# A change to a kernel

A Trainium2 kernel in raw Bass. Each change is traced through the code before it is run; then its result is given, and at the end why.

## The inputs

From the reference program:

~~~python
kernel_name = 'mk_seq_postln_d2_jaxref_r4_7ae0bc'
~~~

The reference program's inputs, by name, type and shape:

~~~text
L0_attn_x: float32 [2, 1024, 512]
L0_attn_cos: float32 [1024, 32]
L0_attn_sin: float32 [1024, 32]
L0_attn_Wq: float32 [512, 512]
L0_attn_Wk: float32 [512, 512]
L0_attn_Wv: float32 [512, 512]
L0_attn_Wo: float32 [512, 512]
L0_ffn_gate_up_packed: int32 [2816, 64]
L0_ffn_gate_up_scales: float16 [4, 2816]
L0_ffn_down_packed: int32 [512, 176]
L0_ffn_down_scales: float16 [11, 512]
L1_attn_Wq: float32 [32, 512]
L1_attn_Wk: float32 [32, 512]
L1_attn_Wog: float32 [512, 512]
L1_attn_Wig: float32 [512, 512]
L1_attn_Wo: float32 [512, 512]
L1_attn_g_norm_w: float32 [512]
L1_ffn_router_weight: float32 [512]
L1_ffn_router_bias: float32 [1]
L1_ffn_w1: float32 [512, 2048]
L1_ffn_b1: float32 [2048]
L1_ffn_w2: float32 [2048, 512]
L1_ffn_b2: float32 [512]
~~~

## The kernel

This version passes the check below. Parts that the changes do not touch are left out, as marked.

~~~python
from contextlib import ExitStack
import concourse.bass as bass
from concourse import mybir
F32 = mybir.dt.float32
F32R = mybir.dt.float32r
F16 = mybir.dt.float16
I32 = mybir.dt.int32
U16 = mybir.dt.uint16
ALU = mybir.AluOpType
ACT = mybir.ActivationFunctionType
AX = mybir.AxisListType
ds = bass.ds
P = 128
NB = 2
T = 1024
C = 512
KC = C // P
BLK = 512
TB = BLK // P
NBLK = NB * T // BLK
# ... lines 21 to 23 left out
LN_EPS = 1e-5
I_FF = 1408
IT = I_FF // P
# ... lines 27 to 30 left out
def three_products(pe, out, lh, ll, rh, rl, first, last):
    pe.matmul(out, lh, rh, start=first, stop=False)
    pe.matmul(out, ll, rh, start=False, stop=False)
    return pe.matmul(out, lh, rl, start=False, stop=last)
def layer_norm_block(dve, n, r, st, mv, var, rstd, filler, s_r, s_st, s_ag, s_var, s_rstd, s_out):
    for t in range(TB):
        dve.wait_ge(s_r, TB * n + t + 1)
        dve.bn_stats(st[:, t, :], r[:, t, :]).then_inc(s_st, 1)
    dve.wait_ge(s_st, TB * n + TB)
    dve.memset(filler[:, :], 0.0)
    for t in range(TB):
        dve.bn_aggr(mv[:, t, :], st[:, t, :]).then_inc(s_ag, 1)
    dve.wait_ge(s_ag, TB * n + TB)
    dve.tensor_scalar(var[:, :], mv[:, :, 1], LN_EPS, None, ALU.add).then_inc(s_var, 1)
    dve.wait_ge(s_rstd, n + 1)
    for t in range(TB):
        dve.tensor_scalar(r[:, t, :], r[:, t, :], mv[:, t, 0:1], rstd[:, t:t + 1], ALU.subtract,
                          ALU.mult).then_inc(s_out, 1)
# ... lines 49 to 53 left out
class Constants:
    def __init__(self, nc, ctx):
        def sb(name, shape, dt=F32):
            return ctx.enter_context(nc.sbuf_tensor(name, shape, dt))
        self.ident = sb("ident", [P, P])
        self.ones = sb("ones", [P, P])
        self.before = sb("before", [P, P])
# ... lines 61 to 64 left out
        self.minus_half = sb("minus_half", [P, TB])
# ... lines 66 to 95 left out
class Carried:
    def __init__(self, nc, ctx):
# ... lines 98 to 100 left out
        ctx.enter_context(nc.sbuf_tensor("arena", [P, size // 4], F32))
        put = self.put
# ... lines 103 to 110 left out
    def put(self, name, shape, at, dt=F32):
        return self.nc.alloc_sbuf_tensor_at(name, shape, dt, offset=self.at + int(at * 1024))
def linear_attention(nc, x_in, xT, wT, gu_packed, gu_scales, dn_packed, carried, const):
    ctx, sems = ExitStack(), []
    ctx.callback(clear_semaphores, nc, sems)
    with ctx:
        def sb(name, shape, dt=F32):
            return ctx.enter_context(nc.sbuf_tensor(name, shape, dt))
        def sem(name):
            sems.append(nc.alloc_semaphore(name))
            return sems[-1]
        put = carried.put
        x, xt_hi, xt_lo, xt_raw = carried.x, carried.xt_hi, carried.xt_lo, carried.xt_raw
        gu_val, dn_val, gu_scale, shift = carried.gu_val, carried.dn_val, carried.gu_scale, carried.shift
        WK, WV, WQ, WO = range(4)
        NT = T // P
        at_of_w = [(108, 116), (124, 132), (140, 160), (168, 176)]
        w_hi = [put(f"a_w_hi{i}", [P, KC, C], at_of_w[i][0], F32R) for i in range(4)]
        w_lo = [put(f"a_w_lo{i}", [P, KC, C], at_of_w[i][1], F32R) for i in range(4)]
        w_raw = [put(f"a_w_raw{i}", [P, KC, C], at_of_w[i][1]) for i in range(4)]
# ... lines 131 to 149 left out
        ps = ctx.enter_context(nc.psum_tensor("ps_attn", [P, 8, 512], F32))
# ... lines 151 to 155 left out
        s_w = [sem(f"a_{name}_loaded") for name in ("wq", "wo")]
        s_wh = [sem(f"a_w_hi_done{i}") for i in range(4)]
        s_wl = [sem(f"a_w_lo_done{i}") for i in range(4)]
        s_xt = [sem(f"a_xt_loaded{n}") for n in range(NBLK)]
        s_xth = sem("a_xt_hi_done")
        s_xtl = sem("a_xt_lo_done")
# ... lines 162 to 186 left out
        s_y = sem("a_out_projected")
# ... lines 188 to 190 left out
        s_out = sem("a_rows_ready")
# ... lines 192 to 204 left out
        def _(sp):
# ... lines 206 to 220 left out
            def rows_of(n, tiles, s):
                first, last = TB * n + tiles[0], TB * n + tiles[-1] + 1
# ... lines 223 to 257 left out
        def _(act):
            def x_high(n):
                act.wait_ge(s_xt[n], 16)
                if n >= 2:
                    act.wait_ge(s_q, KC * (n - 1))
                cols = slice(P, BLK) if n == 0 else slice(0, BLK)
                act.activation(xt_hi[n % 2][:, :, cols], xt_raw[n % 2][:, :, cols], ACT.Copy).then_inc(s_xth, 1)
# ... lines 265 to 352 left out
        def _(dve):
# ... lines 354 to 359 left out
            def x_low(n):
                dve.wait_ge(s_xth, n + 1)
                cols = slice(P, BLK) if n == 0 else slice(0, BLK)
                dve.tensor_tensor(xt_lo[n % 2][:, :, cols], xt_raw[n % 2][:, :, cols], xt_hi[n % 2][:, :, cols].bitcast(F32),
                                  ALU.subtract).then_inc(s_xtl, 1)
# ... lines 365 to 539 left out
        def _(pe):
# ... lines 541 to 604 left out
            def project_out(b, t):
                i = NT * b + t
                pe.wait_ge(s_wl[WO], 1)
                pe.wait_ge(s_atl, i + 1)
                if t < 2:
                    pe.wait_ge(s_kv, b + 1)
                else:
                    pe.wait_ge(s_r, i - 1)
                for c in range(KC):
                    ins = three_products(pe, ps[:, YP + t % 2, :], at_hi[t % 2][:, c, :], at_lo[t % 2][:, c, :],
                                         w_hi[WO][:, c, :], w_lo[WO][:, c, :], c == 0, c == KC - 1)
                ins.then_inc(s_y, 1)
# ... lines 617 to 666 left out
class FinishRows:
    def __init__(self, nc, x, y, junk, const, sb, sem):
        self.x, self.y, self.junk, self.const = x, y, junk, const
# ... lines 670 to 677 left out
        self.s_ye = sem("y_copied")
# ... lines 679 to 686 left out
        self.s_out = sem("fx_out_ready")
# ... lines 688 to 712 left out
    def variance(self, dve, b):
        dve.wait_ge(self.s_st, TB * b + TB)
        dve.memset(self.filler[:, :], 0.0)
        for t in range(TB):
            dve.bn_aggr(self.mv[:, t, :], self.st[:, t, :]).then_inc(self.s_ag, 1)
        dve.wait_ge(self.s_ag, TB * b + TB)
        dve.tensor_scalar(self.var[:, :], self.mv[:, :, 1], LN_EPS, None, ALU.add).then_inc(self.s_var, 1)
# ... lines 720 to 729 left out
DK = 32
DOWN = 2
GLA_EPS = 1e-5
D_FF = 2048
FT = D_FF // P
TOP = T // 2
NT8 = T // P
def feed_forward_to_end(nc, carried, dn_packed, dn_scales, wqkT, wogT, wigT, woT, norm_w, router_w, router_b, x3, score,
# ... lines 738 to 740 left out
    with ctx:
        def sb(name, shape, dt=F32):
            return ctx.enter_context(nc.sbuf_tensor(name, shape, dt))
        def sem(name):
            sems.append(nc.alloc_semaphore(name))
            return sems[-1]
        WQK, WIG, WOG, WO = range(4)
        NW = 4
        REP = P // DK
        w_cols = [P, C, C, C]
        put = carried.put
        x, xt_hi, xt_lo = carried.x, carried.xt_hi, carried.xt_lo
        gu_val, dn_val, gu_scale, shift = carried.gu_val, carried.dn_val, carried.gu_scale, carried.shift
        HS = 3
# ... lines 755 to 760 left out
        f_lo = [put(f"fh_lo{i}", [P, BLK], 178 + 2 * i, F32R) for i in range(HS)]
        nib = [put(f"nib{i}", [P, C], 48 + 2 * i, I32) for i in range(IT - DN_SLOTS)]
        scale = [put(f"scale{i}", [P, C], 184 + i, F16) for i in range(2)]
        scale_hi = [put(f"scale_hi{i}", [P, C], 198 + i, F16) for i in range(2)]
# ... lines 765 to 771 stand in the diff
        o_lo = put("o_lo", [P, KC, BLK], 140, F32R)
        o_f = put("o_f", [P, KC, BLK], 160)
        p_hi = put("p_hi", [P, KC, BLK], 168, F32R)
        p_lo = put("p_lo", [P, KC, BLK], 176, F32R)
# ... lines 776 to 789 left out
        sg = [put(f"gsg{i}", [P, BLK], at_) for i, at_ in enumerate((186, 84, 102, 184))]
# ... lines 791 to 810 left out
        W1, W2 = 0, 1
        chunks = [(W1, 0), (W1, 1)]
        for i in range(D_FF // 256):
            chunks += [(W2, i)] + ([(W1, i + 2)] if i + 2 < D_FF // 256 else [])
        NCH = len(chunks)
# ... lines 816 to 818 left out
        m_hi = [put(f"mw_hi{n}", chunk_shape[chunks[n][0]], chunk_at[n], F32R) for n in range(NCH)]
        m_lo = [put(f"mw_lo{n}", chunk_shape[chunks[n][0]], chunk_at[n] + 4, F32R) for n in range(NCH)]
# ... lines 821 to 824 left out
        xsel = [put(f"xsel{b}", [P, TB, C], 16 * b) for b in range(NB)]
        mxt_hi = put("mxt_hi", [P, KC, BLK], 132, F32R)
        mxt_lo = put("mxt_lo", [P, KC, BLK], 140, F32R)
        h_hi = [put(f"mh_hi{i}", [P, BLK], at_, F32R) for i, at_ in enumerate((188, 190, 102))]
        h_lo = [put(f"mh_lo{i}", [P, BLK], 194 + 2 * i, F32R) for i in range(HS)]
# ... lines 830 to 835 left out
        sel = [sb(f"sel{b}", [P, TB, 2]) for b in range(NB)]
        m_st = put("mst", [P, TB, 6], 150)
        m_mv = put("mmv", [P, TB, 2], 150 + 1 / 8)
        m_var = put("mvar", [P, TB], 150 + 2 / 8)
        m_rstd = put("mrstd", [P, TB], 150 + 3 / 8)
# ... lines 841 to 844 left out
        m_filler = sb("mfiller", [P, 1])
        ps = ctx.enter_context(nc.psum_tensor("ps_gla", [P, 8, 512], F32))
        G, Y, F, A, O, S, OT = 0, 2, 3, 4, 5, 6, 7
        D_COL = 128
        MY, H = 0, 4
        FY, FG = 0, 4
        s_nw = sem("norm_w_loaded")
        s_w = [sem(f"gw_loaded{i}") for i in range(NW)]
        s_fold = sem("norm_w_folded")
        s_wh = sem("gw_hi_done")
        s_wl = sem("gw_lo_done")
# ... lines 856 to 858 left out
        s_xtl = sem("bxt_lo_done")
# ... lines 860 to 874 left out
        s_ftt = sem("features_transposed")
# ... lines 876 to 884 left out
        s_o = sem("o_done")
# ... lines 886 to 892 left out
        s_sg = sem("gsilu_done")
# ... lines 894 to 899 stand in the diff
        s_r = sem("gresidual_added")
# ... lines 901 to 904 left out
        s_out = sem("gx_out_ready")
# ... lines 906 to 935 left out
        s_dn = sem("down_added")
# ... lines 937 to 956 left out
        m_hh = sem("mh_hi_done")
        m_hl = sem("mh_lo_done")
        m_y = sem("my_added")
        m_yt = sem("my_tile_whole")
        m_b2 = sem("b2_weighted")
        m_r = sem("mresidual_added")
        s_mst = sem("mstats_done")
        m_ag = sem("maggregated")
        m_vr = sem("mvar_ready")
        m_rs = sem("mrstd_ready")
        m_out = sem("mx_out_ready")
# ... lines 968 to 972 left out
        rows = FinishRows(nc, x, y_sb, f_junk, const, sb, sem)
        block = ctx.enter_context(nc.Block())
        LAST = NBLK - 1
        T_AT = 8
        FRONT_X, FRONT_QK, FRONT_TOK, FRONT_SUMS = 2, 4, 5, 7
# ... lines 978 to 981 left out
        def unit(b, j, part):
            return 2 * (IT * b + j) + part
# ... lines 984 to 987 left out
        def gate_bank(n, m):
            return Y if n == 0 and m == 2 else G + m % 2
# ... lines 990 to 1000 stand in the diff
            return w.rearrange("p a (k n) -> p (a k) n", n=256) if chunks[n][0] == W1 else w
# ... lines 1002 to 1009 left out
        def _(sp):
# ... lines 1011 to 1021 left out
            sp.dma_start(w_raw[WQK][:, :, 0:2 * DK], wqkT).then_inc(s_w[WQK], 16)
            sp.dma_start(w_raw[WQK][:, :, 2 * DK:P], wqkT).then_inc(s_w[WQK], 16)
            sp.dma_start(nw[:, :], norm_w).then_inc(s_nw, 16)
            sp.dma_start(rb_sb[:, :], router_b.to_broadcast([P, 1])).then_inc(s_rw, 16)
            sp.dma_start(b1_sb[:, :], b1).then_inc(m_b1, 16)
            for j in range(2, IT):
                down_scale(j)
            sp.wait_ge(s_gu, KC * (unit(LAST, 3, 0) + 1))
# ... lines 1030 to 1038 stand in the diff
                    sp.wait_ge(s_sto[1], 16 * TB)
                    sp.wait_ge(s_dot, TB * 2)
                elif n == 2:
# ... lines 1042 to 1081 left out
        def _(act):
# ... lines 1083 to 1085 left out
            def x_high(k, c):
                act.wait_ge(s_tp, KC * (k - 1) + c + 1)
                act.activation(xt_hi[k % 2][:, c, :], ps[:, x_bank(k, c), :], ACT.Copy).then_inc(s_xth, 1)
# ... lines 1089 to 1121 left out
            def softplus(n):
# ... lines 1123 to 1126 left out
                act.activation(soft[:, :, :, :], kx[:, :, :].unsqueeze(2).to_broadcast([P, TB, REP, DK]), ACT.Ln, bias=1.0).then_inc(s_sp, 1)
            def decays(n):
                act.wait_ge(s_sum, n + 1)
                act.wait_ge(s_s, TB * n)
# ... lines 1131 to 1143 stand in the diff
                act.wait_ge(s_s, i + 1)
                if i:
                    act.wait_ge(s_o, i)
                act.activation(s_parts[t % 2][:, :], state[t % 2][:, :], ACT.Copy).then_inc(s_sh, 1)
            def take_o(n, t):
                i = TB * n + t
# ... lines 1150 to 1155 stand in the diff
                act.wait_ge(s_ot, i + 1)
                act.wait_ge(s_pl, KC * n)
# ... lines 1158 to 1166 left out
            def silu(n, m):
                k = KC * n + m
                act.wait_ge(s_go, k + 1)
                if m == 0:
                    act.wait_ge(s_pl, KC * n)
                    act.wait_ge(s_ss, TB * n + TB)
                elif m == 2:
                    act.wait_ge(s_o, TB * n + TB)
                elif m == 3:
                    act.wait_ge(s_ott, TB * n + TB)
                    act.wait_ge(s_ss, TB * n + TB)
                act.activation(sg[m][:, :], ps[:, gate_bank(n, m), :], ACT.Silu).then_inc(s_sg, 1)
# ... lines 1179 to 1203 left out
            def pair_weights(b):
                act.wait_ge(s_sc, 2 * b + 2)
                tiles = slice(NT8 * b, NT8 * (b + 1))
# ... lines 1207 to 1214 left out
            for b in range(NBLK):
                for j in range(IT):
# ... lines 1217 to 1242 left out
                    if b and j == 3:
                        rows.squares(act, b - 1, range(TB))
# ... lines 1245 to 1263 stand in the diff
                        square_o(n, t - 1)
                    if n == 0 and t == 0:
                        rows.squares(act, LAST, range(TB))
                        act.wait_ge(rows.s_ss, TB * NBLK)
# ... lines 1268 to 1283 left out
                silu(n, 1)
                p_high(n, 1)
                if n == 0:
# ... lines 1287 to 1297 stand in the diff
            upper_half(2)
# ... lines 1299 to 1322 left out
        def _(dve):
            def x_low(k, c):
                dve.wait_ge(s_xth, KC * (k - 1) + c + 1)
                dve.tensor_tensor(xt_lo[k % 2][:, c, :], ps[:, x_bank(k, c), :], xt_hi[k % 2][:, c, :].bitcast(F32), ALU.subtract).then_inc(s_xtl, 1)
# ... lines 1327 to 1363 left out
            def softmax_and_sigmoid(n):
# ... lines 1365 to 1371 left out
                dve.tensor_scalar(kx[:, :, :], kx[:, :, :], 1.0, None, ALU.add).then_inc(s_k1, 1)
# ... lines 1373 to 1375 left out
                dve.tensor_reduce(q_sum[:, :], qx[:, :, :], AX.X, ALU.add).then_inc(s_qn, 1)
                dve.wait_ge(s_qn, 3 * n + 1)
# ... lines 1378 to 1396 stand in the diff
                q = q_parts[t % 2]
                for a in (1, 3):
                    part = slice(a * DK, (a + 1) * DK)
                    ins = dve.tensor_tensor(q[part, :], ps[part, F, 2 * P:3 * P], q[part, :].bitcast(F32), ALU.subtract)
                ins.then_inc(s_ql, 1)
            def mask(n, t):
                i = TB * n + t
# ... lines 1404 to 1409 stand in the diff
                dve.wait_ge(s_su, i + 1)
# ... lines 1411 to 1424 left out
            def o_low(n, t):
                i = TB * n + t
                dve.wait_ge(s_oh, i + 1)
                dve.tensor_tensor(o_lo[:, :, t * P:(t + 1) * P], ps[:, OT, :].rearrange("p (m n) -> p m n", m=KC),
                                  o_hi[:, :, t * P:(t + 1) * P].bitcast(F32), ALU.subtract).then_inc(s_ol, 1)
            def mean_square(n):
                dve.wait_ge(s_ss, TB * n + TB)
                dve.wait_ge(s_rms, n)
                dve.tensor_scalar(ms[:, :], ss[n % 2][:, :], 1.0 / C, GLA_EPS, ALU.mult, ALU.add).then_inc(s_ms, 1)
            def gated(n, m):
                k = KC * n + m
# ... lines 1436 to 1441 stand in the diff
                    dve.wait_ge(s_rms, n + 1)
                dve.wait_ge(s_y, i + 1)
                dve.scalar_tensor_tensor(out=x[n][:, t, :], in0=ps[:, y_bank(n, t), :], scalar=rms[n % 2][:, t:t + 1], in1=x[n][:, t, :],
                                         op0=ALU.mult, op1=ALU.add).then_inc(s_r, 1)
                dve.wait_ge(s_r, i + 1)
                dve.memset(filler[:, :], 0.0)
                dve.bn_stats(st[:, t, :], x[n][:, t, :]).then_inc(s_st, 1)
            def variance(n):
                dve.wait_ge(s_st, TB * n + TB)
                dve.memset(filler[:, :], 0.0)
                for t in range(TB):
                    dve.bn_aggr(mv[:, t, :], st[:, t, :]).then_inc(s_ag, 1)
                dve.wait_ge(s_ag, TB * n + TB)
                dve.tensor_scalar(var[:, :], mv[:, :, 1], LN_EPS, None, ALU.add).then_inc(s_var, 1)
# ... lines 1456 to 1460 left out
            def router(n):
                dve.wait_ge(s_out, TB * n + TB)
                dve.wait_ge(s_sc, n)
                if n == 0:
                    dve.wait_ge(s_rw, 32)
                    dve.wait_ge(rows.s_r, TB * NBLK)
                elif n == 2:
                    dve.wait_ge(s_cnt, 3 * NT8 - 1)
                for t in range(TB):
                    dve.wait_ge(s_dot, TB * n + t)
                    dve.tensor_tensor_reduce(out=router_junk[:, :], in0=x[n][:, t, :], in1=rw_sb[:, :], scale=1.0, scalar=0.0,
                                             op0=ALU.mult, op1=ALU.add, accum_out=dot[:, t:t + 1]).then_inc(s_dot, 1)
                dve.wait_ge(s_dot, TB * n + TB)
                dve.tensor_scalar(score[:, TB + TB * n:TB + TB * (n + 1)], dot[:, :], rb_sb[:, 0:1], None, ALU.add).then_inc(s_sc, 1)
            def lower_half(n):
                dve.wait_ge(m_wh, n + 1)
                dve.tensor_tensor(m_lo[n][:, :, :], raw(n), m_hi[n][:, :, :].bitcast(F32), ALU.subtract).then_inc(m_wl, 1)
            def diagonals(b):
                tiles = slice(NT8 * b, NT8 * (b + 1))
# ... lines 1480 to 1487 left out
            def rank(b, t):
# ... lines 1489 to 1532 left out
            def selected_residual(b):
# ... lines 1534 to 1536 left out
                for t in range(TB):
                    dve.wait_ge(m_b2, 2 * TB * b + t + 1)
                    dve.scalar_tensor_tensor(out=xsel[b][:, t, :], in0=b2_sb[:, :], scalar=sel[b][:, t, 1:2], in1=xsel[b][:, t, :],
                                             op0=ALU.mult, op1=ALU.add).then_inc(m_b2, 1)
            def add_outputs(b):
                for t in range(TB):
                    dve.wait_ge(m_yt, TB * b + t + 1)
# ... lines 1544 to 1549 stand in the diff
                    groups(b, j, 0)
                    xn = transposes_at(b, j)
                    if xn is not None:
                        for c in range(KC):
# ... lines 1554 to 1559 stand in the diff
                        if 1 <= j < 1 + IT - DN_SLOTS:
                            nibbles(j - 1)
                    else:
# ... lines 1563 to 1568 left out
                        if j >= IT - 2:
                            for t in range(2 * (j - IT + 2), 2 * (j - IT + 2) + 2):
                                rows.normalise(dve, b - 1, t)
                    if b == 2 and j == 6:
# ... lines 1573 to 1589 stand in the diff
                        rows.mean_square(dve, LAST)
                    if n == 0 and t == 1:
                        rows.add_residual(dve, LAST, 0)
# ... lines 1593 to 1619 left out
                gated(n, 1)
# ... lines 1621 to 1644 stand in the diff
            residual(LAST, 0)
# ... lines 1646 to 1656 left out
            for t in range(NT8):
                rank(1, t)
                lower_half(6 + t)
            for n in range(6 + NT8, NCH):
# ... lines 1661 to 1676 stand in the diff
                i = TB * n + t
                pool.wait_ge(s_ol, i + 1)
                pool.wait_ge(s_p, KC * n)
                tile = slice(t * P, (t + 1) * P)
                pool.tensor_tensor(o_f[:, :, tile], o_hi[:, :, tile].bitcast(F32), o_lo[:, :, tile].bitcast(F32), ALU.add).then_inc(s_of, 1)
# ... lines 1682 to 1689 left out
            def p_low(n, m):
                pool.wait_ge(s_ph, KC * n + m + 1)
                pool.tensor_tensor(p_lo[:, m, :], sg[m][:, :], p_hi[:, m, :].bitcast(F32), ALU.subtract).then_inc(s_pl, 1)
# ... lines 1693 to 1698 left out
            def gather(b, t):
                pool.wait_ge(s_sto[2 * b], 16 * TB)
                pool.wait_ge(s_sto[2 * b + 1], 16 * TB)
                pool.indirect_dma_start(xsel[b][:, t, :], None, x3[0:NT8 * (b + 1)].rearrange("n p c -> (n p) c"),
                                        bass.IndirectOffsetOnAxis(ap=sel[b][:, t, 0:1].bitcast(I32), axis=0)).then_inc(s_sel, 16)
            def store_selected(b, t):
                pool.indirect_dma_start(out.rearrange("n p c -> (n p) c"), bass.IndirectOffsetOnAxis(ap=sel[b][:, t, 0:1].bitcast(I32), axis=0),
                                        xsel[b][:, t, :], None).then_inc(s_fin, 16)
# ... lines 1707 to 1715 stand in the diff
                        pool.wait_ge(s_row, 2 * NT8)
# ... lines 1717 to 1722 left out
                        pool.wait_ge(s_pr, 16)
# ... lines 1724 to 1742 stand in the diff
            def down_weights(j):
# ... lines 1744 to 1747 left out
                pool.tensor_tensor(dn_hi[:, j, :], dn_val[:, j % DN_SLOTS, :], scale_hi[i][:, :], ALU.mult).then_inc(s_dh, 1)
# ... lines 1749 to 1775 left out
            for n in range(NBLK):
# ... lines 1777 to 1786 left out
                p_low(n, 0)
# ... lines 1788 to 1795 stand in the diff
            pool.wait_ge(s_pr0, 16)
# ... lines 1797 to 1799 left out
            for b in range(NB):
                for j in range(FT):
                    pool.wait_ge(m_hh, FT * b + j + 1)
                    pool.wait_ge(m_y, (FT - 1) * b + max(0, j - HS + 1))
                    if j == 0:
# ... lines 1805 to 1815 stand in the diff
            def bank_left(u, c):
                if c == 0:
                    pe.wait_ge(s_g0, u)
                else:
                    pe.wait_ge(s_acc, 3 * (u - 1) + c)
# ... lines 1821 to 1838 left out
            def down_half(k, half):
                b, j = divmod(k, IT)
                if half == 0:
                    pe.wait_ge(s_hh, k + 1)
                    pe.wait_ge(s_hl, k + 1)
                    if b == 0:
                        pe.wait_ge(s_dh, j + 1)
                        pe.wait_ge(s_dl, j + 1)
                for t in range(2 * half, 2 * half + 2):
                    if j == 0 and b:
                        pe.wait_ge(rows.s_ye, TB * (b - 1) + t + 1)
                    ins = three_products(pe, ps[:, FY + t, :], f_hi[k % HS][:, t * P:(t + 1) * P], f_lo[k % HS][:, t * P:(t + 1) * P],
                                         dn_hi[:, j, :], dn_lo[:, j, :], j == 0, j == IT - 1)
                if half == 1:
# ... lines 1853 to 1865 stand in the diff
                    else:
                        pe.wait_ge(s_sg, KC * (k - NBLK - 1) - 1 + c)
                        pe.wait_ge(rows.s_out, TB * (k - NBLK + 1))
                for t in range(TB):
                    ins = pe.transpose(ps[:, x_bank(k, c), t * P:(t + 1) * P], x[k % NBLK][:, t, c * P:(c + 1) * P], const.ident[:, :])
                ins.then_inc(s_tp, 1)
# ... lines 1872 to 1902 left out
            def transpose_features(n, t):
# ... lines 1904 to 1906 left out
                pe.wait_ge(s_ql, i)
# ... lines 1908 to 1913 stand in the diff
            def update(n, t):
# ... lines 1915 to 1925 left out
            def outputs(n, t):
                i = TB * n + t
                first = n % 2 == 0 and t == 0
# ... lines 1929 to 1943 left out
            def gate_x(n, m):
                k = KC * n + m
                if n == 0:
# ... lines 1947 to 1955 stand in the diff
                elif n < LAST:
                    pe.wait_ge(s_xtl, KC * (NBLK + n) + 3 + m)
# ... lines 1958 to 1962 left out
            def gate_o(n, m):
                if m == 0:
                    pe.wait_ge(s_ol, TB * n + TB)
                    pe.wait_ge(s_wl, 3)
                for c in range(KC):
# ... lines 1968 to 1974 stand in the diff
                if n < LAST:
                    pe.wait_ge(s_r, i)
# ... lines 1977 to 1988 stand in the diff
                    pe.wait_ge(s_ol, TB * NBLK)
                    pe.wait_ge(s_ot, TB * NBLK)
                    pe.wait_ge(s_s, TB * NBLK)
                for c in range(KC):
                    if b:
                        pe.wait_ge(m_g, FT * b - KC + c + 1)
# ... lines 1995 to 1997 left out
            def up(b, j):
                if j < 4:
                    pe.wait_ge(m_xtl, KC * b + KC)
                else:
                    pe.wait_ge(m_g, FT * b + j - 3)
                n = chunks.index((W1, j // 2))
                if b == 0:
                    lower_done(pe, n)
                for c in range(KC):
                    ins = three_products(pe, ps[:, H + j % 4, :], m_hi[n][:, c, (j % 2) * P:(j % 2 + 1) * P], m_lo[n][:, c, (j % 2) * P:(j % 2 + 1) * P],
                                         mxt_hi[:, c, :], mxt_lo[:, c, :], c == 0, c == KC - 1)
                ins.then_inc(m_h1, 1)
            def down(b, j):
# ... lines 2011 to 2018 left out
                for t in range(TB):
                    if j == 0 and b:
                        pe.wait_ge(m_r, TB * (b - 1) + t + 1)
                    ins = three_products(pe, ps[:, MY + t, :], h_hi[j % HS][:, t * P:(t + 1) * P], h_lo[j % HS][:, t * P:(t + 1) * P],
                                         m_hi[n][:, j % 2, :], m_lo[n][:, j % 2, :], j == 0, j == FT - 1)
                    if j == FT - 1:
# ... lines 2025 to 2030 stand in the diff
                    pe.wait_ge(s_ot, TB * LAST)
# ... lines 2032 to 2038 left out
            for b in range(NBLK):
                for j in range(IT):
# ... lines 2041 to 2056 left out
                    if k >= 2:
                        down_half(k - 2, 0)
                        if between:
                            down_half(k - 2, 1)
# ... lines 2061 to 2076 stand in the diff
                    if n:
                        project_out(n - 1, t)
                    elif t < 3:
# ... lines 2080 to 2100 left out
                gate_o(n, 2)
                if n == 2:
# ... lines 2103 to 2119 stand in the diff
            selected_transposes(1)
            down(0, FT - 1)
            up(1, 0)
            up(1, 1)
# ... lines 2124 to 2131 stand in the diff
        return a.rearrange("(n p) c -> n p c", p=P)
    def contracted(a):
# ... lines 2134 to 2136 left out
    with ExitStack() as ctx:
        const = Constants(nc, ctx)
        score = ctx.enter_context(nc.sbuf_tensor("score", [P, TB + NB * NT8], F32))
        carried = Carried(nc, ctx)
        linear_attention(nc, tiles(x), contracted(xT), [contracted(w) for w in (wkT, wvT, wqT, woT)],
                         gu_packed.rearrange("(k w) o -> w k o", w=P // NIB), gu_scales, dn_packed, carried, const)
# ... lines 2143 to 2183 left out
~~~

## The check

Each version is built for the chip and then run in the instruction-level simulator with its race detector on. The run must end, and the outputs must be finite and agree with the reference within bounds. A version can fail by a data race, a semaphore race, a deadlock, NaN or inf, wrong values, a read of memory that it has not written, or a refusal by the build. The simulator fills memory that was never written with NaN and refuses most reads of bytes that still belong to an earlier tile.

## Change 1, to the kernel above

~~~diff
--- before.py
+++ after.py
@@ -765,7 +765,7 @@
         scale_lo = [put(f"scale_lo{i}", [P, C], 194 + i, F16) for i in range(2)]
         f_junk = put("fjunk", [P, C], 186)
         w_at = [(188, 190), (94, 86), (76, 108), (116, 124)]
-        w_raw = [put("gw_qk_raw", [P, KC, P], 192)] + [put("gw_raw", [P, KC, C], 64)] * 3
+        w_raw = [put("gw_qk_raw", [P, KC, P], 192)] + [put("gw_raw", [P, KC, C], 64)] * 2 + [put("gwo_raw", [P, KC, C], 124)]
         w_hi = [put(f"gw_hi{i}", [P, KC, w_cols[i]], w_at[i][0], F32R) for i in range(NW)]
         w_lo = [put(f"gw_lo{i}", [P, KC, w_cols[i]], w_at[i][1], F32R) for i in range(NW)]
         o_hi = put("o_hi", [P, KC, BLK], 132, F32R)
@@ -894,6 +894,7 @@
         s_p = sem("p_ready")
         s_ph = sem("p_hi_done")
         s_pl = sem("p_lo_done")
+        s_pll = sem("last_p_lo_done")
         s_y = sem("gy_done")
         s_ms = sem("gmean_square_ready")
         s_rms = sem("grms_ready")
@@ -990,11 +991,12 @@
         def y_bank(n, t):
             return (Y, F)[t % 2] if n == LAST else Y
         def x_bank(k, c):
-            if k <= NBLK:
+            if k <= NBLK + 1:
                 return FG + c
-            return (Y, OT, G + 1, Y)[c] if k == NBLK + 1 else G + c % 2
+            return G + c % 2
         NPL = NB * NT8 // 2
         NPB = NPL // NB
+        PLAIN_0 = 2
         routed = score[:, TB:TB + NB * NT8]
         def raw(n):
             w = m_raw[n % SLOTS][:, :, :]
@@ -1030,9 +1032,9 @@
             sp.dma_start(w_raw[WIG][:, :, :], wigT).then_inc(s_w[WIG], 16)
             sp.wait_ge(s_wl, 2)
             sp.dma_start(w_raw[WOG][:, :, :], wogT).then_inc(s_w[WOG], 16)
+            sp.wait_ge(s_dn, IT * NBLK)
+            sp.dma_start(w_raw[WO][:, :, :], woT).then_inc(s_w[WO], 16)
             sp.dma_start(rw_sb[:, :], router_w.to_broadcast([P, C])).then_inc(s_rw, 16)
-            sp.wait_ge(s_wl, 3)
-            sp.dma_start(w_raw[WO][:, :, :], woT).then_inc(s_w[WO], 16)
             def chunk(n):
                 kind, i = chunks[n]
                 if n == 0:
@@ -1131,13 +1133,21 @@
                 act.activation(decay[:, :, :, :].rearrange("p a t d -> p (a t d)"), ps[:, qk_bank(n), :], ACT.Exp, scale=-1.0)
                 act.activation(grow[:, :, :].rearrange("p t d -> p (t d)"), ps[:, qk_bank(n), 0:P], ACT.Exp)
                 act.activation(dec[:, :], ps[:, token_bank(n), D_COL:D_COL + TB], ACT.Exp, scale=-1.0).then_inc(s_dec, 1)
-            def take_features(n, t):
+            def take_pairs(n, t):
                 i = TB * n + t
                 act.wait_ge(s_ftt, i + 1)
-                act.wait_ge(s_pl, KC * n)
+                if n:
+                    act.wait_ge(s_pl, KC * n - 2)
                 if i >= 2:
                     act.wait_ge(s_o, i - 1)
                 act.activation(pair_t[t % 2][:, :, :].rearrange("d a n -> d (a n)"), ps[0:2 * DK, F, 0:2 * P], ACT.Copy).then_inc(s_pt, 1)
+            def take_queries(n, t):
+                i = TB * n + t
+                act.wait_ge(s_ftt, i + 1)
+                if n:
+                    act.wait_ge(s_pl, KC * n - 1)
+                if i >= 2:
+                    act.wait_ge(s_o, i - 1)
                 act.activation(q_parts[t % 2][:, :], ps[:, F, 2 * P:3 * P], ACT.Copy).then_inc(s_qh, 1)
             def state_high(n, t):
                 i = TB * n + t
@@ -1150,6 +1160,7 @@
                 act.wait_ge(s_o, i + 1)
                 act.wait_ge(s_ott, i)
                 act.wait_ge(s_ss, i)
+                act.wait_ge(s_pl, KC * n)
                 act.activation(o_tok[:, :], ps[:, O, :], ACT.Copy).then_inc(s_ot, 1)
             def square_o(n, t):
                 i = TB * n + t
@@ -1245,19 +1256,20 @@
                     if b == 2 and j == 4:
                         weight_high(WQK)
             f_high(IT * NBLK - 1)
+            for c in range(KC):
+                x_high(NBLK + 1, c)
             act.wait_ge(s_gu, KC * (unit(LAST, IT - 1, 1) + 1))
             weight_high(WIG)
             for t in (3, 2, 0, 1):
                 rows.take(act, LAST, t, ps[:, FY + t, :], s_dn)
             for n in range(NBLK):
                 for t in range(TB):
-                    take_features(n, t)
-                    if n == 0:
-                        for c in (range(3), range(3, 4), (), ())[t]:
-                            x_high(NBLK + 1, c)
-                    elif n < LAST:
+                    if n == 0 or t:
+                        take_pairs(n, t)
+                    take_queries(n, t)
+                    if 0 < n < LAST:
                         x_high(NBLK + n + 1, t)
-                    elif t in (1, 2):
+                    elif n == LAST and t in (1, 2):
                         upper_half(t - 1)
                     state_high(n, t)
                     if t:
@@ -1287,11 +1299,13 @@
                     fold_norm_w(range(2, KC))
                 if n < LAST:
                     decays(n + 1)
+                silu(n, 2)
                 if n == 2:
                     take_scores(0, O)
-                silu(n, 2)
                 p_high(n, 2)
                 silu(n, 3)
+                if n < LAST:
+                    take_pairs(n + 1, 0)
                 p_high(n, 3)
                 if n == 2:
                     pair_weights(0)
@@ -1378,19 +1392,27 @@
                 dve.reciprocal(q_inv[:, :], q_sum[:, :]).then_inc(s_qn, 1)
                 dve.wait_ge(s_qn, 3 * n + 2)
                 dve.tensor_tensor(qs[:, :, :], qx[:, :, :], q_inv[:, :].unsqueeze(2).to_broadcast([P, TB, DK]), ALU.mult).then_inc(s_qn, 1)
-            def features(n):
-                def copies(v):
-                    return v.unsqueeze(2).to_broadcast([P, TB, REP, DK])
+            def copies(v):
+                return v.unsqueeze(2).to_broadcast([P, TB, REP, DK])
+            def key_pairs(n):
                 dve.wait_ge(s_dec, n + 1)
                 dve.wait_ge(s_qn, 3 * n + 3)
                 dve.wait_ge(s_su, TB * n)
                 dve.tensor_tensor(k_pair[:, :, 0, :], ks[:, :, :], grow[:, :, :], ALU.mult)
                 dve.tensor_tensor(k_pair[:, :, 1, :], ks[:, :, :], decay[:, 1, :, :], ALU.mult)
+            def query_pairs(n):
                 for a in range(2):
                     half = slice(a * HALF, (a + 1) * HALF)
                     dve.tensor_tensor(q_pair[half, :, a, :], qs[half, :, :], decay[half, 0, :, :], ALU.mult)
+            def query_copies(n):
                 dve.tensor_tensor(q_state[:, :, :, :], copies(qs[:, :, :]), copies(decay[:, 2, :, :]), ALU.mult)
+            def key_copies(n):
                 dve.tensor_tensor(k_end[:, :, :, :], copies(ks[:, :, :]), copies(decay[:, 3, :, :]), ALU.mult).then_inc(s_ft, 1)
+            def features(n):
+                key_pairs(n)
+                query_pairs(n)
+                query_copies(n)
+                key_copies(n)
             def q_low(n, t):
                 i = TB * n + t
                 dve.wait_ge(s_qh, i + 1)
@@ -1404,6 +1426,8 @@
                 dve.wait_ge(s_a, i + 1)
                 if i >= 2:
                     dve.wait_ge(s_o, i - 1)
+                if n:
+                    dve.wait_ge(s_pl, KC * n - 1)
                 dve.tensor_tensor(at[t % 2][:, :], ps[:, A, 0:P], const.upto[:, :], ALU.mult).then_inc(s_at, 1)
             def next_state(n, t):
                 i = TB * n + t
@@ -1436,6 +1460,9 @@
                 dve.wait_ge(s_sg, k + 1)
                 dve.wait_ge(s_of, TB * n + TB)
                 dve.tensor_tensor(sg[m][:, :], sg[m][:, :], o_f[:, m, :], ALU.mult).then_inc(s_p, 1)
+            def last_p_low(m):
+                dve.wait_ge(s_ph, KC * LAST + m + 1)
+                dve.tensor_tensor(p_lo[:, m, :], sg[m][:, :], p_hi[:, m, :].bitcast(F32), ALU.subtract).then_inc(s_pll, 1)
             def residual(n, t):
                 i = TB * n + t
                 if t == 0:
@@ -1544,6 +1571,22 @@
                     dve.wait_ge(m_b2, 2 * TB * b + TB + t + 1)
                     dve.scalar_tensor_tensor(out=xsel[b][:, t, :], in0=ps[:, MY + t, :], scalar=sel[b][:, t, 1:2], in1=xsel[b][:, t, :],
                                              op0=ALU.mult, op1=ALU.add).then_inc(m_r, 1)
+            def finish_selected(t):
+                x_ = xsel[1][:, t, :]
+                dve.wait_ge(m_yt, TB + t + 1)
+                dve.wait_ge(m_b2, 3 * TB + t + 1)
+                dve.scalar_tensor_tensor(out=x_, in0=ps[:, MY + t, :], scalar=sel[1][:, t, 1:2], in1=x_, op0=ALU.mult, op1=ALU.add).then_inc(m_r, 1)
+                dve.wait_ge(m_r, TB + t + 1)
+                dve.bn_stats(m_st[:, t, :], x_).then_inc(s_mst, 1)
+                dve.wait_ge(s_mst, TB + t + 1)
+                dve.memset(m_filler[:, :], 0.0)
+                dve.bn_aggr(m_mv[:, t, :], m_st[:, t, :]).then_inc(m_ag, 1)
+                dve.wait_ge(m_ag, TB + t + 1)
+                dve.tensor_scalar(m_var[:, t:t + 1], m_mv[:, t, 1:2], LN_EPS, None, ALU.add).then_inc(m_vr, 1)
+            def normalise_selected(t):
+                x_ = xsel[1][:, t, :]
+                dve.wait_ge(m_rs, t + 2)
+                dve.tensor_scalar(x_, x_, m_mv[:, t, 0:1], m_rstd[:, t:t + 1], ALU.subtract, ALU.mult).then_inc(m_out, 1)
             dve.memset(counts[:, 1, :], 0.0).then_inc(s_czero, 1)
             for b in range(NBLK):
                 for j in range(IT):
@@ -1554,6 +1597,10 @@
                             x_low(xn, c)
                     if b == LAST and j == FRONT_TOK:
                         softmax_and_sigmoid(0)
+                    if b == LAST and j == FRONT_SUMS + 1:
+                        key_pairs(0)
+                    if b == LAST and j == FRONT_SUMS + 2:
+                        query_copies(0)
                     groups(b, j, 1)
                     if b == 0:
                         down_scales(j)
@@ -1573,17 +1620,18 @@
                         weight_low(WQK)
                     if b == LAST and j == FRONT_SUMS + 1:
                         dve.wait_ge(s_zero, 1)
-                        features(0)
+                        query_pairs(0)
+                    if b == LAST and j == FRONT_SUMS + 2:
+                        key_copies(0)
+            for c in range(KC):
+                x_low(NBLK + 1, c)
             weight_low(WIG)
             for n in range(NBLK):
                 for t in range(TB):
                     q_low(n, t)
                     next_state(n, t)
                     mask(n, t)
-                    if n == 0:
-                        for c in (range(3), range(3, 4), (), ())[t]:
-                            x_low(NBLK + 1, c)
-                    elif n < LAST:
+                    if 0 < n < LAST:
                         x_low(NBLK + n + 1, t)
                     state_low(n, t)
                     if n == 0 and t == 0:
@@ -1621,24 +1669,24 @@
                 if n == 0:
                     rows.add_residual(dve, LAST, 3)
                     rows.variance(dve, LAST)
+                if n == 1:
+                    router(0)
                 if n < LAST:
                     features(n + 1)
                 else:
                     rank(0, 7)
                 if n == 0:
                     folded_low(range(2, KC))
-                if n == 2:
-                    rank(0, 0)
-                elif n == 1:
-                    router(0)
                 gated(n, 2)
                 if n == 2:
-                    rank(0, 1)
+                    for t in range(3):
+                        rank(0, t)
+                elif n == LAST:
+                    variance(2)
+                    last_p_low(2)
+                    lower_half(0)
                 gated(n, 3)
-                if n == 2:
-                    rank(0, 2)
-            variance(2)
-            lower_half(0)
+            last_p_low(3)
             lower_half(1)
             normalise(2)
             router(2)
@@ -1661,16 +1709,22 @@
                 lower_half(n)
             dve.wait_ge(m_b2l, 16)
             for b in range(NB):
-                for k in range(NPB * b, NPB * (b + 1) + 1):
-                    if k < NPB * (b + 1):
+                first, behind = ((0, PLAIN_0), (PLAIN_0, NPL))[b]
+                for k in range(first, behind + 1):
+                    if k < behind:
                         plain_statistics(k)
-                    if k > NPB * b:
+                    if k > first:
                         plain_normalise(k - 1)
                 selected_residual(b)
                 if b + 1 < NB:
                     selected_low(b + 1)
-                add_outputs(b)
-                layer_norm_block(dve, b, xsel[b], m_st, m_mv, m_var, m_rstd, m_filler, m_r, s_mst, m_ag, m_vr, m_rs, m_out)
+                    add_outputs(b)
+                    layer_norm_block(dve, b, xsel[b], m_st, m_mv, m_var, m_rstd, m_filler, m_r, s_mst, m_ag, m_vr, m_rs, m_out)
+            for t in range(TB):
+                finish_selected(t)
+                if t:
+                    normalise_selected(t - 1)
+            normalise_selected(TB - 1)
         @block.gpsimd
         def _(pool):
             def join_o(n, t):
@@ -1707,9 +1761,9 @@
             def plain_rstd(k):
                 pool.wait_ge(s_pvar, k + 1)
                 pool.tensor_tensor(p_rstd[k % 2][:, :], p_var[k % 2][:, :], const.minus_half[:, 0:2], ALU.pow).then_inc(s_prstd, 1)
-            def selected_rstd(b):
-                pool.wait_ge(m_vr, b + 1)
-                pool.tensor_tensor(m_rstd[:, :], m_var[:, :], const.minus_half[:, :], ALU.pow).then_inc(m_rs, 1)
+            def selected_rstd(tiles, k):
+                pool.wait_ge(m_vr, k + 1)
+                pool.tensor_tensor(m_rstd[:, tiles], m_var[:, tiles], const.minus_half[:, tiles], ALU.pow).then_inc(m_rs, 1)
             def between(b, j):
                 if b == 0:
                     if j == ROUTE:
@@ -1724,19 +1778,20 @@
                     if ROUTE + 5 <= j < ROUTE + 7:
                         gather(1, 2 * (j - ROUTE - 5))
                         gather(1, 2 * (j - ROUTE - 5) + 1)
-                    if PLAIN <= j < PLAIN + NPB:
-                        plain_rstd(j - PLAIN)
+                    if j >= FT - PLAIN_0:
+                        plain_rstd(j - FT + PLAIN_0)
                 else:
                     if j == 2:
-                        selected_rstd(0)
-                    if j == 4:
+                        selected_rstd(slice(0, TB), 0)
+                    if PLAIN <= j < PLAIN + NPL - PLAIN_0:
+                        plain_rstd(PLAIN_0 + j - PLAIN)
+                    if j == STORE:
                         pool.wait_ge(m_out, TB)
                         plain_stored(pool, NPB)
-                    if 4 <= j < 4 + TB:
-                        store_selected(0, j - 4)
-                    if PLAIN <= j < PLAIN + NPB:
-                        plain_rstd(NPB + j - PLAIN)
-            PLAIN = 10
+                    if STORE <= j < STORE + TB:
+                        store_selected(0, j - STORE)
+            PLAIN = 3
+            STORE = 9
             ROUTE = 7
             pool.memset(q_pair[:, :, :, :], 0.0).then_inc(s_zero, 1)
             pool.iota(pair[:, :, 0].bitcast(I32), pattern=[[P, NB * NT8]], base=0, channel_multiplier=1).then_inc(s_id, 1)
@@ -1788,8 +1843,9 @@
                 p_low(n, 1)
                 if n == LAST:
                     scatter(0, 7)
-                p_low(n, 2)
-                p_low(n, 3)
+                else:
+                    p_low(n, 2)
+                    p_low(n, 3)
                 if n == 0:
                     rows.inverse_std(pool, LAST)
             inverse_std(2)
@@ -1805,11 +1861,14 @@
                         pool.wait_ge(m_yt, TB * b)
                     pool.tensor_tensor(h_lo[j % HS][:, :], h[j % 2][:, :], h_hi[j % HS][:, :].bitcast(F32), ALU.subtract).then_inc(m_hl, 1)
                     between(b, j)
-            selected_rstd(1)
             plain_stored(pool, NPL)
             for t in range(TB):
-                pool.wait_ge(m_out, TB + t + 1)
-                store_selected(1, t)
+                selected_rstd(slice(t, t + 1), t + 1)
+                if t:
+                    pool.wait_ge(m_out, TB + t)
+                    store_selected(1, t - 1)
+            pool.wait_ge(m_out, TB + TB)
+            store_selected(1, TB - 1)
             pool.wait_ge(s_fin, 16 * TB * NB)
         @block.tensor
         def _(pe):
@@ -1853,13 +1912,8 @@
                     ins.then_inc(s_dn, 1)
             def transpose_x(k, c):
                 if k == NBLK + 1:
-                    if c == 0:
-                        pe.wait_ge(rows.s_ye, TB * LAST + 2)
-                        pe.wait_ge(rows.s_out, TB * 2)
-                    elif c == 2:
-                        pe.wait_ge(rows.s_ye, TB * NBLK)
-                    elif c == 3:
-                        pe.wait_ge(s_xtl, KC * (k - 1) + 1)
+                    bank_left(unit(NBLK, 0, 0), c)
+                    pe.wait_ge(rows.s_out, TB * 2)
                 elif k > NBLK:
                     if c >= 2:
                         pe.wait_ge(s_xtl, KC * (k - 1) + c - 1)
@@ -1908,6 +1962,7 @@
                 if i == 0:
                     pe.wait_ge(rows.s_ye, TB * LAST + 1)
                     pe.wait_ge(s_acc, 3 * unit(NBLK, 0, 0))
+                    pe.wait_ge(s_xtl, KC * (NBLK + 1))
                 pe.transpose(ps[0:2 * DK, F, 0:P], k_pair[:, t, :, :].rearrange("p a d -> p (a d)"), const.ident[:, :])
                 pe.transpose(ps[0:2 * DK, F, P:2 * P], q_pair[:, t, :, :].rearrange("p a d -> p (a d)"), const.ident[:, :])
                 pe.transpose(ps[:, F, 2 * P:3 * P], q_state[:, t, :, :].rearrange("p r d -> p (r d)"), const.ident[:, :]).then_inc(s_ftt, 1)
@@ -1947,9 +2002,7 @@
                     if m == 0:
                         pe.wait_ge(rows.s_ye, TB * NBLK)
                         pe.wait_ge(s_wl, 2)
-                    elif m < 3:
-                        pe.wait_ge(s_xtl, KC * NBLK + 2 + m)
-                    else:
+                    elif m == 3:
                         pe.wait_ge(s_sg, 2)
                 elif m >= 2:
                     pe.wait_ge(s_sg, k - 1)
@@ -1968,7 +2021,21 @@
                     ins = three_products(pe, ps[:, gate_bank(n, m), :], w_hi[WOG][:, c, m * P:(m + 1) * P], w_lo[WOG][:, c, m * P:(m + 1) * P],
                                          o_hi[:, c, :], o_lo[:, c, :], False, c == KC - 1)
                 ins.then_inc(s_go, 1)
-            def project_out(n, t):
+            def project_chunks(n, t, chunks_of_c):
+                i = TB * n + t
+                for c in chunks_of_c:
+                    if t == 0:
+                        if n < LAST:
+                            pe.wait_ge(s_pl, KC * n + c + 1)
+                        elif c < 2:
+                            pe.wait_ge(s_pl, KC * LAST + c + 1)
+                        else:
+                            pe.wait_ge(s_pll, c - 1)
+                    ins = three_products(pe, ps[:, y_bank(n, t), :], p_hi[:, c, t * P:(t + 1) * P], p_lo[:, c, t * P:(t + 1) * P],
+                                         w_hi[WO][:, c, :], w_lo[WO][:, c, :], c == 0, c == KC - 1)
+                if c == KC - 1:
+                    ins.then_inc(s_y, 1)
+            def out_bank_left(n, t):
                 i = TB * n + t
                 if n == 0 and t == 0:
                     pe.wait_ge(s_wl, 4)
@@ -1977,12 +2044,10 @@
                 else:
                     pe.wait_ge(s_r, max(i - 1, TB * n))
                 if t == 0:
-                    pe.wait_ge(s_pl, KC * n + KC)
                     pe.wait_ge(s_ot, TB * n + TB)
-                for c in range(KC):
-                    ins = three_products(pe, ps[:, y_bank(n, t), :], p_hi[:, c, t * P:(t + 1) * P], p_lo[:, c, t * P:(t + 1) * P],
-                                         w_hi[WO][:, c, :], w_lo[WO][:, c, :], c == 0, c == KC - 1)
-                ins.then_inc(s_y, 1)
+            def project_out(n, t):
+                out_bank_left(n, t)
+                project_chunks(n, t, range(KC))
             def selected_transposes(b):
                 pe.wait_ge(s_sel, 16 * TB * (b + 1))
                 if b == 0:
@@ -2025,6 +2090,15 @@
                         ins.then_inc(m_yt, 1)
                 if j < FT - 1:
                     ins.then_inc(m_y, 1)
+            def last_downs(first):
+                for t in range(TB):
+                    for j in range(first, FT):
+                        pe.wait_ge(m_hh, FT + j + 1)
+                        pe.wait_ge(m_hl, FT + j + 1)
+                        n = chunks.index((W2, j // 2))
+                        ins = three_products(pe, ps[:, MY + t, :], h_hi[j % HS][:, t * P:(t + 1) * P], h_lo[j % HS][:, t * P:(t + 1) * P],
+                                             m_hi[n][:, j % 2, :], m_lo[n][:, j % 2, :], False, j == FT - 1)
+                    ins.then_inc(m_yt, 1)
             def broadcast_scores(b, bank):
                 pe.wait_ge(s_diag, b + 1)
                 if b == 0:
@@ -2061,16 +2135,16 @@
                     project(b, j, 1)
                     if k >= 2 and not between:
                         down_half(k - 2, 1)
-            for k in range(IT * NBLK - 2, IT * NBLK):
-                down_half(k, 0)
-                down_half(k, 1)
+            down_half(IT * NBLK - 2, 0)
+            down_half(IT * NBLK - 2, 1)
+            for c in range(KC):
+                transpose_x(NBLK + 1, c)
+            down_half(IT * NBLK - 1, 0)
+            down_half(IT * NBLK - 1, 1)
             for n in range(NBLK):
                 for t in range(TB):
                     transpose_features(n, t)
-                    if n == 0:
-                        for c in (range(3), range(3, 4), (), ())[t]:
-                            transpose_x(NBLK + 1, c)
-                    elif n < LAST:
+                    if 0 < n < LAST:
                         transpose_x(NBLK + n + 1, t)
                     update(n, t)
                     scores(n, t)
@@ -2103,17 +2177,21 @@
                     broadcast_scores(0, O)
                 gate_x(n, 3)
                 gate_o(n, 3)
-            project_out(LAST, 0)
-            project_out(LAST, 1)
+            for t in range(2):
+                out_bank_left(LAST, t)
+                project_chunks(LAST, t, range(KC - 1))
+            for t in range(2):
+                project_chunks(LAST, t, range(KC - 1, KC))
             selected_transposes(0)
             project_out(LAST, 2)
             project_out(LAST, 3)
-            for j in range(4):
+            for j in range(5):
                 up(0, j)
             broadcast_scores(1, MY + 2)
-            down(0, 0)
-            down(0, 1)
-            for j in range(4, FT):
+            up(0, 5)
+            for j in range(4):
+                down(0, j)
+            for j in range(6, FT):
                 up(0, j)
                 down(0, j - 2)
             down(0, FT - 2)
@@ -2124,8 +2202,7 @@
             for j in range(2, FT):
                 up(1, j)
                 down(1, j - 2)
-            down(1, FT - 2)
-            down(1, FT - 1)
+            last_downs(FT - 2)
 def transformer_two_layers(nc, x, xT, wqT, wkT, wvT, woT, gu_packed, gu_scales, dn_packed, dn_scales,
                            wqkT, wogT, wigT, wo1T, norm_w, router_w, router_b, w1, b1, w2, b2, out):
     def tiles(a):
~~~

### Trace

1. Inventory.
- `w_raw[WO]` moves from 64 to 124 KiB. New `s_pll`. `x_bank(NBLK+1, c)` becomes `FG + c` (banks 4-7). `PLAIN_0 = 2`.
- SP: `woT` waits `s_dn` 44; the `s_wl` 3 wait goes.
- ACT: `take_features` splits into pairs and queries with looser `s_pl` waits; `take_o` gains one. `x_high(5, c)` moves ahead of `rows.take`. `silu(n, 2)` moves ahead of `take_scores`. `take_pairs(n+1, 0)` sits before `p_high(n, 3)`.
- DVE: features split, `last_p_low`, `finish_selected`, ranks and router moved, plain tiles split 2/6.
- Pool: `selected_rstd` per tile, new slots for plain and stores, `p_low(LAST, 2..3)` dropped.
- PE: `transpose_x(5, c)` earlier, `project_chunks`, `last_downs`, new order of `up`/`down`.

2. `w_raw[WO]` covers 124-132 KiB (4·512·4 = 8 KiB), exactly `w_lo[WO]`. Does the low half destroy its source? Shapes and elements coincide, so the low half is an in-place elementwise write with `w_hi` at 116. The separation from WOG's raw at 64 makes the removed `s_wl` 3 wait unnecessary for that buffer. Older tenants: `s_dn` 44 means the last down matmul finished. The places of `y_sb` and the down weights are left out, so only this much is established.

3. `transpose_x(5, c)`: `bank_left(88, c)` waits `s_g0` 88, then `s_acc` 262, 263, 264. The block has 2·11·4 = 88 units and 3 accumulations each, 264 in all, so these can be met. `rows.s_out` 8 covers x[1]. xt slot 1 was read by block 3's projections; the transposes follow them on PE, where matmuls complete in order, and `x_high` waits `s_tp` 17..20. Next writers of banks 4-7 are behind `pe.wait_ge(s_xtl, KC * (NBLK + 1))` = 20, and `x_low(5, c)` brings exactly 20. Is there a cycle? ACT runs `f_high(43)`, then `x_high`; PE transposes after down 42 and needs neither down 43 nor `rows.take`. None.

4. Removed `s_xtl` 19 and 20 waits in `gate_x(0, m)`: they protected G+1 and Y, which block 5's transposes no longer use. FY banks 0-2 are released by `rows.s_ye` 16 at m == 0. G+1's reuse at m == 3 keeps `s_sg` 2.

5. `take_pairs(n+1, 0)`: for n = 0 it waits `s_ftt` 5, `s_pl` 2, `s_o` 3. PE reaches `transpose_features(1, 0)` directly after `gate_o(0, 3)`; `project_out(0, 0)` comes later. Features(1) on DVE precede `gated(0, 2)` and need `decays(1)`, before `silu(0, 2)` on ACT. `gated(0, 3)` needs only `silu(0, 3)`, already issued. So the wait is satisfied before `p_high(0, 3)`. `pair_t[0]` was last read by tile 2, and `s_o` 3 says that finished. The relaxed counts KC·n−2 and KC·n−1 mean sg[1] and sg[2] are drained. Where `pair_t`, `q_parts` and `at` lie is left out; sizes fit those two 2 KiB areas (2×1 KiB; 4×512 B), and `mask` carries the matching −1 wait. The reverse direction is ordered: `silu(n, 0)` waits `s_ss` 4n+4 before `silu(n, 1)`.

6. Last block's low halves: Pool stops `s_pl` at 14. Printed waits reach at most 12, plus 13 and 14 for c = 0, 1 of LAST. c = 2, 3 wait `s_pll` 1, 2, which DVE posts. `last_p_low(2)` waits `s_ph` 15, from `p_high(3, 2)`, which needs `gated(3, 2)` issued earlier. No cycle. Its write to `p_lo` against block 2's projection depends on `p_high`'s wait, left out as before.

7. Split projection: t = 0 to Y, t = 1 to F, chunks 0-2 each, then chunk 3. Each bank has one group with start at c == 0, so interleaving does not clear the other's bits. With `range(3)` the last c is 2 and no `s_y` fires; chunk 3 posts it once for each t. The trailing t = 1 chunks follow t = 0's waits on PE.

8. DVE order: `lower_half(0)` now runs before `gated(3, 3)`, so `gate_o(3, 3)` may be running. Does `m_lo[0]` cover WOG or o? `chunk_at` is left out. `m_hi[0]` is already written at t = 1 of block 3; nothing printed puts the +4 half on a live buffer. `key_pairs(0)` moves between the groups of j = 8 and waits `s_dec` 1; sums are at j = 7, and the spot of `decays(0)` is left out. `query_pairs(0)` keeps `s_zero`. `s_ft` fires once, at j = 9, after all four feature writes. For n = 2, `rank(0, 0..2)` follows `gated(2, 2)`, whose silu no longer sits behind `take_scores`.

9. PE start of the experts: `up(0, 4)` waits `m_g` 1 and now precedes `broadcast_scores(1, MY + 2)`. If ACT took these scores before its first gelu, this would be a cycle. ACT's lines there are left out and cannot decide it. `up(0, 5)` needs `m_g` 2 and the same chunk 3; activations 0-2 fit HS = 3 slots before any down. DVE's lower halves up to 5 precede `rank(1, t)`. Downs 0-3 then free the slots.

10. `last_downs(14)`: `m_y` stops at 15 + 14 = 29; Pool's largest wait is 15 + 13 = 28. Tiles t run j = 14, 15 with start False onto open banks 0-3, whose groups were started at j = 0. Slots 2 and 0 hold both, and both hi and lo are awaited. `m_yt` ends at 8.

11. Final rows: `m_vr` is 1 after half 0, then 2..5. Pool waits t + 2, posts `m_rs` 2..5; `normalise_selected(t)` waits t + 2. `m_b2` 13..16, `m_r` 5..8, `s_mst` and `m_ag` 5..8 match. Each same-engine read of a statistic follows a semaphore wait. Pool's t = 1 waits `m_out` 5, produced after `finish_selected(1)`, which needs nothing from Pool's last loop. No cycle. Old columns of `m_var` were consumed before `m_rs` 1.

12. Plain tiles: Pool does k = 0, 1 at j = 14, 15; k = 2..7 at j = 3..8 of half 1. DVE does 0, 1, then half 0's norm (needs `m_rs` 1, Pool j = 2), then 2..7. Store at j = 9 waits `m_out` 4 and plain 4 stored. Orders agree; `store_selected(1, ...)` follows `plain_stored(pool, NPL)`.

13. The printed counts all close. The riskiest new access is `transpose_x(5, c)` into banks 4-7, closed by `bank_left(88, c)` before it and `s_xtl` 20 after it. The residue is the delayed score broadcast, the left-out wait of `p_high`, the spot of `decays(0)` and unseen addresses, none of which shows a fault. A pass is forecast.

Verdict before the run: it passes the check (chance of passing: 69 in 100).

### Result

The version passed the check. It also gave the right result on a Trainium2 chip.

## Why change 1 passed

A near version deadlocked:

~~~text
DeadlockException: Deadlock detected!
simulate(): machine quiescent with 12 timeline(s) still parked — deadlock:
  Core 0: ACT waits for SP, SP waits for DVE, DVE waits for ACT.
  Core 0: ACT is stuck at I-3684 (EventSemaphore, just before kernel.py:1214): mw_loaded0 (Sem170) is 0 and must be >= 16. SP I-2843 (DMACopy, kernel.py:1047) would add 16, but comes 9 instructions after I-2826, where SP is stuck; 5 more instructions would add to it.
[cut]
~~~

From that version to this one:

~~~diff
--- before.py
+++ after.py
@@ -1270,5 +1270,5 @@
                     if 0 < n < LAST:
                         x_high(NBLK + n + 1, t)
-                    elif t in (1, 2):
+                    elif n == LAST and t in (1, 2):
                         upper_half(t - 1)
                     state_high(n, t)
~~~

The easiest place to break is the rewritten branch in ACT's token loop. Before the change, n == 0 took the first arm, n < LAST the second, and `upper_half` ran only in block LAST. The change drops the first arm and leaves `if 0 < n < LAST`, so n == 0 falls through to the `elif`. `elif n == LAST and t in (1, 2):` keeps it out.

In the near version `elif t in (1, 2):` lets n = 0, t = 1 call `upper_half(0)` ahead of `state_high(0, 1)`. The message shows ACT held on mw_loaded0 at 0, wanting 16. SP would start that copy 9 instructions after I-2826, where SP is stuck. The printed `chunk(0)` waits for `s_sto[1]` and then `s_dot` at TB * 2 = 8, which takes router(0) and router(1) on DVE, far later. DVE likely sits at `state_low(0, 1)`, needing the `state_high` queued behind ACT's wait. The message names engines, not SP's or DVE's semaphore, so those two waits are likely only. In block LAST, the routers of blocks 0 and 1 no longer depend on ACT work queued behind this call. The deciding rule comes from the code and the message: an in-order queue must not wait on a load that needs its own later work.

The trace in hindsight. The forecast was right, but the riskiest place was missed: step 1's inventory omits the new `n == LAST` guard, and no step runs n = 0, t = 1 through the rewritten branch. Step 8 comes nearest with "already written at t = 1 of block 3", which is true only through that guard. Step 13 chose `transpose_x(5, c)` instead; its closing lines, `bank_left(88, c)` and `s_xtl` 20, recount correctly. Steps 2, 5, 6, 8 and 9 rested partly on left-out lines. The pass settles for this kernel the delayed `broadcast_scores`, the places of `decays(0)` and `m_lo[0]`, and the placement of the raw WO weights.

To carry over. When an arm of an if/elif chain is removed because its work moved elsewhere, run every old trip of that arm through the remaining conditions, and check whether it now reaches a wait for a load that depends on later work of the same engine.
